# A change to a kernel

A Trainium2 kernel in raw Bass. Each change is traced through the code before it is run; then its result is given, and at the end why.

## The inputs

The reference program's inputs, by name, type and shape:

~~~text
dense_ctx: float32 [2048, 16]
ids: int32 [2048, 32]
tbl_0: float32 [125000, 16]
tbl_1: float32 [12500, 16]
tbl_2: float32 [1000, 16]
tbl_3: float32 [1250, 16]
tbl_4: float32 [12500, 16]
tbl_5: float32 [1000, 16]
tbl_6: float32 [1250, 16]
tbl_7: float32 [12500, 16]
tbl_8: float32 [1250, 16]
tbl_9: float32 [12500, 16]
tbl_10: float32 [1250, 16]
tbl_11: float32 [1250, 16]
tbl_12: float32 [1250, 16]
tbl_13: float32 [125000, 16]
tbl_14: float32 [1250, 16]
tbl_15: float32 [12500, 16]
tbl_16: float32 [12500, 16]
tbl_17: float32 [125000, 16]
tbl_18: float32 [12500, 16]
tbl_19: float32 [1250, 16]
tbl_20: float32 [1000, 16]
tbl_21: float32 [12500, 16]
tbl_22: float32 [1000, 16]
tbl_23: float32 [125000, 16]
tbl_24: float32 [12500, 16]
tbl_25: float32 [125000, 16]
tbl_26: float32 [12500, 16]
tbl_27: float32 [1250, 16]
tbl_28: float32 [12500, 16]
tbl_29: float32 [1000, 16]
tbl_30: float32 [125000, 16]
tbl_31: float32 [125000, 16]
W_top1: float32 [208, 512]
b_top1: float32 [512]
W_top2: float32 [512, 256]
b_top2: float32 [256]
W_top3: float32 [256, 1]
L0_rec_W0: float32 [32, 32, 64]
L0_rec_W1: float32 [32, 64, 64]
L0_rec_W2: float32 [32, 64, 64]
~~~

## The kernel

This version passes the check below.

~~~python
import concourse.bass as bass
from concourse import mybir
from contextlib import ExitStack
F32 = mybir.dt.float32
I32 = mybir.dt.int32
ALU = mybir.AluOpType
ACT = mybir.ActivationFunctionType
AX = mybir.AxisListType
P = 128
B, M, D, H = 2048, 32, 16, 64
NLAYER = 3
TILES = B // P
STEPS = 2 * TILES
CH = 512
DC = CH // P
COLS = 2 * CH
QUAD = 32
FB = 8
WIN = 8
ROWS = P + FB
ROWS_DMAS = 5
TCOLS = D * P
A_TILES = 4
B_TILES = WIN - A_TILES
GROUPS = ((0, 2), (2, 2))
NA, NB_ = 3, 2
POOL_TILES = {1: (0, 2), 2: (4, 4)}
POOL_SLOT = {1: 4, 2: 0}
SLOT_TILES = 2
NSLOT = 4
SLOTS = {0: (("c", 0, 2), ("c", 2, 2)),
         1: (("x", 0, 2), ("x", 2, 2), ("x", 4, 2), ("x", 6, 2), ("s", 2, 2), ("s", 4, 2), ("s", 6, 2)),
         2: (("x", 0, 2), ("x", 2, 2), ("x", 4, 2), ("x", 6, 2), ("s", 0, 2), ("s", 2, 2))}
X_SLOTS = 4
TR_SLOT = {1: 5, 2: 2}
TURN = {0: 1, 2: 2, **{s: (s + 3) // 2 for s in range(3, STEPS - 4, 2)}}
IDS = 4
F1, F2 = 512, 256
NB = B // CH
ORDER = [(0, 0), (0, 1)]
for _s in range(STEPS + 1):
    ORDER += [(1, _s)] if _s < STEPS else []
    ORDER += [(0, _s + 1)] if 1 <= _s < STEPS - 1 else []
    ORDER += [(2, _s - 1)] if _s >= 1 else []
RUN = {run: n for n, run in enumerate(ORDER)}
FIRST_SLOT = {run: sum(len(SLOTS[layer]) for layer, _ in ORDER[:n]) for n, run in enumerate(ORDER)}
def x_slots_end(layer, s):
    return FIRST_SLOT[layer, s] + X_SLOTS
def slots_end(layer, s):
    return FIRST_SLOT[layer, s] + len(SLOTS[layer])
def turned(s):
    return 1 + sum(at < s for at in TURN)
def row_field(r):
    return r % FB + FB * (r // QUAD % (M // FB))
PARTNER_BLOCKS = tuple((g, lo, hi, shift) for g in range(P // QUAD)
                       for lo, hi, shift in ((0, g, 0), (g, P // QUAD, 1)) if lo < hi)
def partner_row(p):
    g, i, u = p // QUAD, p // FB % (QUAD // FB), p % FB
    return QUAD * i + FB + u - (i >= g)
def cin(nc, dense_t, ids, tables, w_top1, b_top1, w_top2, b_top2, w_top3, w0_pair, w0_swap,
        w0_own, w1, w2, rows_dram, z_dram, out):
    ctx = ExitStack()
    with ctx:
        def sb(name, shape, dt=F32):
            return ctx.enter_context(nc.sbuf_tensor(name, shape, dt))
        def ps(name, shape):
            return ctx.enter_context(nc.psum_tensor(name, shape, F32))
        def sem(name):
            return ctx.enter_context(nc.semaphore(name))
        ident = sb("ident", [P, P])
        ids_sb = sb("ids_sb", [P, IDS, M], I32)
        emb = [sb(f"emb{q}", [P, M, D]) for q in range(2)]
        x0t = sb("x0t", [P, M // FB, P])
        partner = sb("partner", [P, 2, CH])
        squares = sb("squares", [M, 2, CH])
        rep_a = [sb(f"rep_a{n}", [P, A_TILES, COLS]) for n in range(NA)]
        rep_b = [sb(f"rep_b{n}", [P, B_TILES, COLS]) for n in range(NB_)]
        slots = [sb(f"slot{n}", [P, 2, SLOT_TILES, CH]) for n in range(NSLOT)]
        pool_prod = {layer: sb(f"pool_prod{layer}", [P, 2, n, CH]) for layer, (_, n) in POOL_TILES.items()}
        x_sb = {layer: sb(f"x_sb{layer}", [P, 2, CH]) for layer in (1, 2)}
        s_sb = {layer: sb(f"s_sb{layer}", [P, 2, CH]) for layer in (1, 2)}
        relu01 = sb("relu01", [P, P, D])
        relu2 = sb("relu2", [P, P, D])
        z01 = sb("z01", [P, P])
        z2 = sb("z2", [P, P])
        w0_sb = sb("w0_sb", [P, A_TILES, H])
        w0_own_sb = sb("w0_own_sb", [M, H])
        w12_sb = [sb(f"w{n}_sb", [P, 2 * WIN, H]) for n in (1, 2)]
        b1_sb = sb("b1_sb", [P, F1 // P])
        b2_sb = sb("b2_sb", [P, F2 // P])
        wt3 = sb("wt3", [P, F2 // P])
        w0_swap_sb = relu2[:, :, :].rearrange("p b d -> p (b d)")[:, 0:A_TILES * H]\
            .rearrange("p (t k) -> p t k", k=H)
        flat = [rep_a[n][:, :, :].rearrange("p a b -> p (a b)") for n in range(NA)]
        z_all = flat[2][:, 0:2 * B].rearrange("p (l n) -> p l n", l=2)
        flat_b = rep_b[0][:, :, :].rearrange("p a b -> p (a b)")
        wt1 = [flat_b[:, F1 * n:F1 * (n + 1)] for n in range(2)]
        wt2 = flat_b[:, 2 * F1:2 * F1 + 4 * F2].rearrange("p (t n) -> p t n", t=F1 // P)
        h1 = [flat[n // 2][:, 2 * B // 2 * (n % 2):2 * B // 2 * (n % 2 + 1)].rearrange("p (t c) -> p t c", t=F1 // P)
              for n in range(NB)]
        h2 = [pool_prod[2][:, :, :, :].rearrange("p c t n -> p (c t) n")[:, 2 * n:2 * n + 2, :] for n in range(NB)]
        y_sb = x_sb[1][:, 0, :]
        acc = [ps(f"acc{n}", [P, CH]) for n in range(2)]
        x_ps = ps("x_ps", [P, 2, CH])
        s_ps = ps("s_ps", [P, 2, CH])
        tr = ps("tr", [P, 2, CH])
        partner_ps = [s_ps if s == 1 else tr for s in range(STEPS)]
        mlp_banks = [bank[:, c, :] for bank in (tr, x_ps, s_ps) for c in range(2)]
        ids_in = [sem(f"ids_in{n}") for n in range(IDS)]
        weights_in = sem("weights_in")
        w0_in = sem("w0_in")
        w0_summed = sem("w0_summed")
        ident_made = sem("ident_made")
        gathered = [sem(f"gathered{q}") for q in range(2)]
        transposed = sem("transposed")
        x0t_ready = sem("x0t_ready")
        rows_stored = sem("rows_stored")
        partner_in = sem("partner_in")
        partner_shown = sem("partner_shown")
        squared = sem("squared")
        rep_a_in = [[sem(f"rep_a{n}_in{g}") for g in range(len(GROUPS))] for n in range(NA)]
        rep_b_in = [[sem(f"rep_b{n}_in{g}") for g in range(len(GROUPS))] for n in range(NB_)]
        slot_full = sem("slot_full")
        slot_used = sem("slot_used")
        pool_full = {layer: sem(f"pool_full{layer}") for layer in (1, 2)}
        pool_used = {layer: sem(f"pool_used{layer}") for layer in (1, 2)}
        x_kept = {layer: sem(f"x_kept{layer}") for layer in (1, 2)}
        s_kept = {layer: sem(f"s_kept{layer}") for layer in (1, 2)}
        x_ready = {layer: sem(f"x_ready{layer}") for layer in (1, 2)}
        s_ready = {layer: sem(f"s_ready{layer}") for layer in (1, 2)}
        relu01_kept = [sem(f"relu{layer}_kept") for layer in range(2)]
        relu2_kept = sem("relu2_kept")
        z01_summed = sem("z01_summed")
        z2_summed = sem("z2_summed")
        z01_stored = sem("z01_stored")
        z2_stored = sem("z2_stored")
        mlp_in = sem("mlp_in")
        wt2_in = sem("wt2_in")
        z_early_in = sem("z_early_in")
        z_late_in = sem("z_late_in")
        mlp_full = sem("mlp_full")
        mlp_out = sem("mlp_out")
        y_stored = sem("y_stored")
        block = ctx.enter_context(nc.Block())
        def rep_tiles(s, t, n):
            if t < A_TILES:
                return rep_a[s % NA][:, t:t + n, :].rearrange("p t (c n) -> p c t n", c=2)
            return rep_b[s % NB_][:, t - A_TILES:t - A_TILES + n, :].rearrange("p t (c n) -> p c t n", c=2)
        def partner_rows(s, lo, hi, shift):
            return bass.AP(tensor=rows_dram.tensor,
                           offset=(ROWS * (s // 2 % 2) + QUAD * lo + FB - shift) * TCOLS + COLS * (s % 2),
                           ap=[[QUAD * TCOLS, hi - lo], [TCOLS, FB], [1, COLS]])
        @block.sync
        def _(sp):
            def load_ids(i):
                if i >= IDS:
                    sp.wait_ge(gathered[i % 2], 16 * M * ((i - IDS) // 2 + 1))
                sp.dma_start(ids_sb[:, i % IDS, :], ids[bass.ts(i, P), :]).then_inc(ids_in[i % IDS], 16)
            def store_rows(i):
                if i >= 2:
                    for s in (2 * i - 4, 2 * i - 3):
                        sp.wait_ge(partner_in, 16 * len(PARTNER_BLOCKS) * (s + 1))
                        for g in range(len(GROUPS)):
                            sp.wait_ge(rep_a_in[s % NA][g], 16 * (s // NA + 1))
                            sp.wait_ge(rep_b_in[s % NB_][g], 16 * (s // NB_ + 1))
                sp.wait_ge(x0t_ready, i + 1)
                for n in range(QUAD // FB):
                    sp.dma_start(bass.AP(tensor=rows_dram.tensor, offset=(ROWS * (i % 2) + FB * n) * TCOLS,
                                         ap=[[P, P], [QUAD * TCOLS, M // FB], [1, P]]),
                                 x0t[:, :, :]).then_inc(rows_stored, 16)
                sp.dma_start(bass.AP(tensor=rows_dram.tensor, offset=(ROWS * (i % 2) + P) * TCOLS,
                                     ap=[[P, P], [1, P]]), x0t[:, 0, :]).then_inc(rows_stored, 16)
            def windows(s, t, n):
                return bass.AP(tensor=rows_dram.tensor,
                               offset=(ROWS * (s // 2 % 2) + t) * TCOLS + COLS * (s % 2),
                               ap=[[TCOLS, P], [TCOLS, n], [1, COLS]])
            def load_a(s, g):
                t, n = GROUPS[g]
                sp.dma_start(rep_a[s % NA][:, t:t + n, :], windows(s, t, n)).then_inc(rep_a_in[s % NA][g], 16)
            def load_b(s):
                for g, (t, n) in enumerate(GROUPS):
                    sp.dma_start(rep_b[s % NB_][:, t:t + n, :], windows(s, A_TILES + t, n))\
                        .then_inc(rep_b_in[s % NB_][g], 16)
            def load_partner(s):
                if s > 0:
                    sp.wait_ge(rows_stored, 16 * ROWS_DMAS * (s // 2 + 1))
                    sp.wait_ge(partner_shown, s)
                    sp.wait_ge(squared, s)
                for g, lo, hi, shift in PARTNER_BLOCKS:
                    sp.dma_start(partner[QUAD * g + FB * lo:QUAD * g + FB * hi, :, :]
                                 .rearrange("p c n -> p (c n)"), partner_rows(s, lo, hi, shift))\
                        .then_inc(partner_in, 16)
            def store_z01(i):
                sp.wait_ge(z01_summed, i + 1)
                sp.dma_start(z_dram[0, :, bass.ts(i, P)], z01[:, :]).then_inc(z01_stored, 16)
            def store_z2(j):
                sp.wait_ge(z2_summed, j + 1)
                for half in range(2):
                    sp.dma_start(z_dram[1, 0:H, bass.ts(2 * j + half, P)], z2[H * half:H * half + H, :])\
                        .then_inc(z2_stored, 16)
            for i in range(IDS):
                load_ids(i)
            sp.dma_start(w0_sb[:, :, :], w0_pair).then_inc(w0_in, 16)
            sp.dma_start(w0_swap_sb, w0_swap).then_inc(w0_in, 16)
            sp.dma_start(w0_own_sb[:, :], w0_own).then_inc(w0_in, 16)
            for n, w in enumerate((w1, w2)):
                sp.dma_start(w12_sb[n][:, :, :], w).then_inc(weights_in, 16)
            sp.dma_start(b1_sb[:, :], b_top1.rearrange("(t p) -> p t", p=P),
                         allow_slow_non_contiguous=True).then_inc(weights_in, 16)
            sp.dma_start(b2_sb[:, :], b_top2.rearrange("(t p) -> p t", p=P),
                         allow_slow_non_contiguous=True).then_inc(weights_in, 16)
            sp.dma_start(wt3[:, :], w_top3.rearrange("(t p) o -> p (t o)", p=P),
                         allow_slow_non_contiguous=True).then_inc(weights_in, 16)
            store_rows(0)
            sp.wait_ge(rows_stored, 16 * ROWS_DMAS)
            for g in range(len(GROUPS)):
                load_a(0, g)
            load_partner(1)
            for g in range(len(GROUPS)):
                load_a(1, g)
            for s in range(2):
                load_b(s)
            for s in range(STEPS - 1):
                if s >= 3 and s + 2 < STEPS:
                    load_partner(s + 2)
                if s % 2 == 0 and s >= 2:
                    store_z01(s // 2 - 1)
                if s % 4 == 1 and s >= 5:
                    store_z2((s - 5) // 4)
                if s in TURN:
                    store_rows(TURN[s])
                if s < 3:
                    load_partner(s + 2)
                if s >= 1:
                    sp.wait_ge(slot_full, x_slots_end(2, s - 1))
                    sp.wait_ge(pool_full[2], s)
                    load_b(s + 1)
                if s + 2 < STEPS:
                    for g in range(len(GROUPS)):
                        if s >= 1:
                            sp.wait_ge(slot_full, x_slots_end(2, s - 1) + g + 1)
                        load_a(s + 2, g)
                if s % 2 == 0 and s // 2 + IDS < TILES:
                    load_ids(s // 2 + IDS)
            sp.wait_ge(slot_full, slots_end(2, STEPS - 3))
            sp.dma_start(z_all[H:H + D, 1, :], dense_t).then_inc(mlp_in, 16)
            early = 3 * CH
            sp.wait_ge(z01_stored, 16 * early // P)
            sp.wait_ge(z2_stored, 16 * early // P)
            sp.dma_start(z_all[:, 0, 0:early], z_dram[0, :, 0:early]).then_inc(z_early_in, 16)
            sp.dma_start(z_all[0:H, 1, 0:early], z_dram[1, 0:H, 0:early]).then_inc(z_early_in, 16)
            sp.wait_ge(slot_full, x_slots_end(2, STEPS - 2))
            sp.wait_ge(pool_full[2], STEPS - 1)
            sp.dma_start(wt1[0], w_top1[0:2 * H, :]).then_inc(mlp_in, 16)
            sp.dma_start(wt1[1][0:H + D, :], w_top1[2 * H:, :]).then_inc(mlp_in, 16)
            sp.dma_start(wt2, w_top2.rearrange("(t p) n -> p t n", p=P)).then_inc(wt2_in, 16)
            store_z01(TILES - 1)
            sp.wait_ge(z01_stored, 16 * TILES)
            sp.dma_start(z_all[:, 0, early:], z_dram[0, :, early:]).then_inc(z_late_in, 16)
            store_z2(TILES // 2 - 1)
            sp.wait_ge(z2_stored, 16 * TILES)
            sp.dma_start(z_all[0:H, 1, early:], z_dram[1, 0:H, early:]).then_inc(z_late_in, 16)
            sp.wait_ge(mlp_out, NB * (F1 // P + F2 // P) + 1)
            sp.dma_start(out.rearrange("(n c) o -> n (c o)", c=CH), y_sb[0:P:P // NB, :]).then_inc(y_stored, 16)
            sp.wait_ge(y_stored, 16)
        @block.gpsimd
        def _(pool):
            def gather(i, ms):
                pool.wait_ge(ids_in[i % IDS], 16 * (i // IDS + 1))
                if i >= 2:
                    pool.wait_ge(transposed, i - 1)
                for m in ms:
                    nc.gpsimd.indirect_dma_start(
                        emb[i % 2][:, m, :], None, tables[m][:, :],
                        bass.IndirectOffsetOnAxis(ap=ids_sb[:, i % IDS, m:m + 1], axis=0),
                    ).then_inc(gathered[i % 2], 16)
            def gather_half(n):
                if n < 2 * TILES:
                    gather(n // 2, range(M // 2 * (n % 2), M // 2 * (n % 2 + 1)))
            def products(layer, s):
                t, n = POOL_TILES[layer]
                if layer == 1:
                    pool.wait_ge(rep_a_in[s % NA][0], 16 * (s // NA + 1))
                else:
                    for g in range(len(GROUPS)):
                        pool.wait_ge(rep_b_in[s % NB_][g], 16 * (s // NB_ + 1))
                pool.wait_ge(s_kept[layer], s + 1)
                if s > 0:
                    pool.wait_ge(pool_used[layer], s)
                nc.gpsimd.tensor_tensor(
                    pool_prod[layer][:, :, :, :],
                    s_sb[layer][:, :, :].unsqueeze(2).broadcast_to([P, 2, n, CH]),
                    rep_tiles(s, t, n), ALU.mult).then_inc(pool_full[layer], 1)
            nc.gpsimd.memset(ident[:, :], 0.0).then_inc(ident_made, 1)
            pool.wait_ge(ident_made, 1)
            nc.gpsimd.affine_select(out=ident[:, :], in_=ident[:, :], compare_op=ALU.not_equal, fill=1.0,
                                    base=0, pattern=[[-1, P]], channel_multiplier=1).then_inc(ident_made, 1)
            gather(0, range(M))
            gather(1, range(M))
            products(1, 0)
            gather_half(4)
            for s in range(STEPS):
                if s + 1 < STEPS:
                    products(1, s + 1)
                products(2, s)
                gather_half(s + 5)
        @block.vector
        def _(dve):
            def product(layer, s, k):
                n = FIRST_SLOT[layer, s] + k
                of, t, width = SLOTS[layer][k]
                if n >= NSLOT:
                    dve.wait_ge(slot_used, n - NSLOT + 1)
                if of == "c":
                    dve.wait_ge(partner_shown, s + 1)
                    dve.wait_ge(rep_a_in[s % NA][k], 16 * (s // NA + 1))
                    x = partner_ps[s]
                elif of == "x":
                    if layer == 1 and t >= A_TILES:
                        dve.wait_ge(rep_b_in[s % NB_][(t - A_TILES) // 2], 16 * (s // NB_ + 1))
                    dve.wait_ge(x_ready[layer], s + 1)
                    x = x_ps
                else:
                    dve.wait_ge(s_ready[layer], s + 1)
                    x = s_ps
                nc.vector.tensor_tensor(slots[n % NSLOT][:, :, 0:width, :],
                                        x[:, :, :].unsqueeze(2).broadcast_to([P, 2, width, CH]),
                                        rep_tiles(s, t, width), ALU.mult).then_inc(slot_full, 1)
            def sum01(i):
                dve.wait_ge(relu01_kept[0], 2 * i + 2)
                dve.wait_ge(relu01_kept[1], 2 * i + 2)
                if i > 0:
                    dve.wait_ge(z01_stored, 16 * i)
                nc.vector.tensor_reduce(z01[:, :], relu01[:, :, :], AX.X, ALU.add).then_inc(z01_summed, 1)
            def sum2(j):
                dve.wait_ge(relu2_kept, 4 * j + 4)
                if j > 0:
                    dve.wait_ge(z2_stored, 32 * j)
                nc.vector.tensor_reduce(z2[:, :], relu2[:, :, :], AX.X, ALU.add).then_inc(z2_summed, 1)
            dve.wait_ge(w0_in, 16 * 3)
            nc.vector.tensor_tensor(w0_sb[:, :, :], w0_sb[:, :, :], w0_swap_sb, ALU.add).then_inc(w0_summed, 1)
            for s in range(2):
                for k in range(len(SLOTS[0])):
                    product(0, s, k)
            for s in range(STEPS + 1):
                if s < STEPS:
                    for k in range(X_SLOTS):
                        product(1, s, k)
                if s % 2 == 0 and s >= 2:
                    sum01(s // 2 - 1)
                if s % 4 == 1 and s >= 5:
                    sum2((s - 5) // 4)
                if s < STEPS:
                    for k in range(X_SLOTS, len(SLOTS[1])):
                        product(1, s, k)
                if 1 <= s < STEPS - 1:
                    for k in range(len(SLOTS[0])):
                        product(0, s + 1, k)
                if s >= 1:
                    for k in range(len(SLOTS[2])):
                        product(2, s - 1, k)
            sum2(TILES // 2 - 1)
        @block.tensor
        def _(pe):
            def transpose(i, after):
                pe.wait_ge(gathered[i % 2], 16 * M * (i // 2 + 1))
                if after is not None:
                    pe.wait_ge(slot_full, slots_end(0, after))
                for j in range(M // FB):
                    of = emb[i % 2][:, FB * j:FB * (j + 1), :].rearrange("p m d -> p (m d)")
                    last = nc.tensor.transpose(tr[:, 0, P * j:P * (j + 1)], of, ident[:, :])
                last.then_inc(transposed, 1)
            def pair_tile(bank, weight, moving, start, stop):
                for c in range(2):
                    last = nc.tensor.matmul(bank[H * c:H * c + H, :], weight, moving[:, c, :],
                                            start=start, stop=stop)
                return last
            def take_bank(layer, s):
                n = RUN[layer, s]
                if n >= 2:
                    earlier, at = ORDER[n - 2]
                    if earlier < 2:
                        pe.wait_ge(x_kept[earlier + 1], at + 1)
                    else:
                        pe.wait_ge(relu2_kept, at + 1)
                return acc[n % 2]
            def layer_of(layer, s, turn=None, after=None):
                bank = take_bank(layer, s)
                weights = w12_sb[layer - 1] if layer else w0_sb
                first = True
                if layer == 0:
                    pe.wait_ge(squared, s + 1)
                    pair_tile(bank, w0_own_sb[:, :], squares, True, False)
                    first = False
                for k, (of, t, width) in enumerate(SLOTS[layer]):
                    if turn is not None and k == TR_SLOT[layer]:
                        transpose(turn, after)
                    if layer and k == POOL_SLOT[layer]:
                        tp, n = POOL_TILES[layer]
                        pe.wait_ge(pool_full[layer], s + 1)
                        for j in range(n):
                            last = pair_tile(bank, weights[:, WIN + tp + j, :], pool_prod[layer][:, :, j, :],
                                             first, False)
                            first = False
                        last.then_inc(pool_used[layer], 1)
                    at = FIRST_SLOT[layer, s] + k
                    pe.wait_ge(slot_full, at + 1)
                    for j in range(width):
                        w = t + j + (WIN if of == "s" else 0)
                        last = pair_tile(bank, weights[:, w, :], slots[at % NSLOT][:, :, j, :], first,
                                         (k, j) == (len(SLOTS[layer]) - 1, width - 1))
                        first = False
                    last.then_inc(slot_used, 1)
            pe.wait_ge(ident_made, 2)
            transpose(0, None)
            pe.wait_ge(w0_summed, 1)
            layer_of(0, 0)
            layer_of(0, 1)
            pe.wait_ge(weights_in, 16 * 5)
            for s in range(STEPS + 1):
                if s < STEPS:
                    layer_of(1, s, TURN[0] if s == 0 else None, 0)
                if 1 <= s < STEPS - 1:
                    layer_of(0, s + 1)
                if s >= 1:
                    layer_of(2, s - 1, TURN.get(s), s + 1)
            pe.wait_ge(mlp_in, 16 * 3)
            pe.wait_ge(z_early_in, 32)
            u = 0
            nbank = len(mlp_banks)
            for n in range(NB):
                cols = slice(CH * n, CH * (n + 1))
                if n == NB - 1:
                    pe.wait_ge(z_late_in, 32)
                for t in range(F1 // P):
                    if u >= nbank:
                        pe.wait_ge(mlp_out, u - nbank + 1)
                    nc.tensor.matmul(mlp_banks[u % nbank], wt1[0][:, P * t:P * (t + 1)], z_all[:, 0, cols],
                                     start=True, stop=False)
                    nc.tensor.matmul(mlp_banks[u % nbank], wt1[1][0:H + D, P * t:P * (t + 1)],
                                     z_all[0:H + D, 1, cols], start=False, stop=True).then_inc(mlp_full, 1)
                    u += 1
            pe.wait_ge(wt2_in, 16)
            for n in range(NB):
                for t in range(F2 // P):
                    pe.wait_ge(mlp_out, max(u - nbank + 1, (n + 1) * (F1 // P)))
                    for q in range(F1 // P):
                        last = nc.tensor.matmul(mlp_banks[u % nbank], wt2[:, q, P * t:P * (t + 1)], h1[n][:, q, :],
                                                start=(q == 0), stop=(q == F1 // P - 1))
                    last.then_inc(mlp_full, 1)
                    u += 1
            pe.wait_ge(mlp_out, u)
            for q in range(F2 // P):
                for n in range(NB):
                    last = nc.tensor.matmul(mlp_banks[0][32 * n:32 * n + 1, :], wt3[:, q:q + 1],
                                            h2[n][:, q, :], start=(q == 0), stop=(q == F2 // P - 1))
            last.then_inc(mlp_full, 1)
        @block.scalar
        def _(act):
            def take_x0t(i):
                act.wait_ge(transposed, i + 1)
                if i > 0:
                    act.wait_ge(rows_stored, 16 * ROWS_DMAS * i)
                nc.scalar.activation(x0t[:, :, :].rearrange("p j b -> p (j b)"), tr[:, 0, :], ACT.Copy)\
                    .then_inc(x0t_ready, 1)
            def show_partner(s):
                act.wait_ge(partner_in, 16 * len(PARTNER_BLOCKS) * (s + 1))
                if s != 1:
                    act.wait_ge(x0t_ready, turned(s - 1))
                if s >= 2:
                    act.wait_ge(slot_full, slots_end(0, 0 if s == 2 else s - 1))
                nc.scalar.activation(partner_ps[s][:, :, :], partner[:, :, :], ACT.Copy).then_inc(partner_shown, 1)
            def square(s):
                act.wait_ge(partner_in, 16 * len(PARTNER_BLOCKS) * (s + 1))
                if s >= 1:
                    act.wait_ge(slot_used, FIRST_SLOT[0, s - 1] + 1)
                nc.scalar.activation(squares[:, :, :], partner[0:M, :, :], ACT.Square).then_inc(squared, 1)
            def keep_x(layer, s):
                act.wait_ge(slot_used, slots_end(layer - 1, s))
                if layer == 2:
                    act.wait_ge(pool_used[1], s + 1)
                if s > 0:
                    act.wait_ge(x_ready[layer], s)
                    act.wait_ge(s_kept[layer], s)
                    act.wait_ge(relu01_kept[layer - 1], s)
                bank = acc[RUN[layer - 1, s] % 2]
                for c in range(2):
                    for half in range(2):
                        last = nc.scalar.activation(x_sb[layer][H * half:H * half + H, c, :],
                                                    bank[H * c:H * c + H, :], ACT.Relu)
                last.then_inc(x_kept[layer], 1)
            def keep_s(layer, s):
                act.wait_ge(x_kept[layer], s + 1)
                if s > 0:
                    act.wait_ge(pool_full[layer], s)
                    act.wait_ge(s_ready[layer], s)
                for quad in range(P // QUAD):
                    of = QUAD * (quad ^ 1)
                    last = nc.scalar.activation(s_sb[layer][QUAD * quad:QUAD * (quad + 1), :, :],
                                                x_sb[layer][of:of + QUAD, :, :], ACT.Copy)
                last.then_inc(s_kept[layer], 1)
            def show_x(layer, s, after):
                act.wait_ge(x_kept[layer], s + 1)
                if after is not None:
                    act.wait_ge(slot_full, x_slots_end(*after))
                nc.scalar.activation(x_ps[:, :, :], x_sb[layer][:, :, :], ACT.Copy).then_inc(x_ready[layer], 1)
            def show_s(layer, s, after):
                act.wait_ge(s_kept[layer], s + 1)
                if after is not None:
                    act.wait_ge(slot_full, slots_end(*after))
                nc.scalar.activation(s_ps[:, :, :], s_sb[layer][:, :, :], ACT.Copy).then_inc(s_ready[layer], 1)
            def keep_relu01(layer, s):
                act.wait_ge(x_kept[layer + 1], s + 1)
                if layer == 0 and s % 2 == 0 and s > 0:
                    act.wait_ge(z01_summed, s // 2)
                d = 2 * (s % 2) * DC
                nc.scalar.activation(
                    relu01[H * layer:H * layer + H, :, d:d + 2 * DC].rearrange("k b d -> k d b"),
                    x_sb[layer + 1][0:H, :, :].rearrange("k c (d b) -> k (c d) b", d=DC), ACT.Copy)\
                    .then_inc(relu01_kept[layer], 1)
            def keep_relu2(s):
                half = s // 2 % 2
                act.wait_ge(slot_used, slots_end(2, s))
                if s % 4 == 0 and s > 0:
                    act.wait_ge(z2_summed, s // 4)
                elif s == 0:
                    act.wait_ge(w0_summed, 1)
                bank = acc[RUN[2, s] % 2]
                for c in range(2):
                    d = (2 * (s % 2) + c) * DC
                    last = nc.scalar.activation(
                        relu2[H * half:H * half + H, :, d:d + DC].rearrange("k b d -> k d b"),
                        bank[H * c:H * c + H, :].rearrange("k (d b) -> k d b", d=DC), ACT.Relu)
                last.then_inc(relu2_kept, 1)
            take_x0t(0)
            act.wait_ge(rows_stored, 16 * ROWS_DMAS)
            for g, lo, hi, shift in PARTNER_BLOCKS:
                act.dma_start(partner[QUAD * g + FB * lo:QUAD * g + FB * hi, :, :].rearrange("p c n -> p (c n)"),
                              partner_rows(0, lo, hi, shift)).then_inc(partner_in, 16)
            show_partner(0)
            square(0)
            show_partner(1)
            square(1)
            keep_x(1, 0)
            show_x(1, 0, None)
            keep_s(1, 0)
            keep_relu01(0, 0)
            show_s(1, 0, (0, 1))
            keep_x(1, 1)
            keep_s(1, 1)
            take_x0t(1)
            show_x(1, 1, (1, 0))
            keep_x(2, 0)
            keep_s(2, 0)
            keep_relu01(1, 0)
            show_s(1, 1, (1, 0))
            for s in range(1, STEPS + 1):
                if s >= 2:
                    keep_relu2(s - 2)
                if s + 1 < STEPS:
                    show_partner(s + 1)
                    square(s + 1)
                show_x(2, s - 1, (1, s) if s < STEPS else (2, s - 2))
                if s < STEPS:
                    keep_relu01(0, s)
                show_s(2, s - 1, (1, s) if s < STEPS else (2, s - 2))
                if s < STEPS:
                    keep_x(2, s)
                if s + 1 < STEPS:
                    keep_x(1, s + 1)
                    keep_s(1, s + 1)
                if s in TURN:
                    take_x0t(TURN[s])
                if s + 1 < STEPS:
                    show_x(1, s + 1, (2, s - 1))
                if s < STEPS:
                    keep_s(2, s)
                    keep_relu01(1, s)
                if s + 1 < STEPS:
                    show_s(1, s + 1, (2, s - 1))
            keep_relu2(STEPS - 1)
            act.wait_ge(weights_in, 16 * 5)
            act.wait_ge(pool_used[2], STEPS)
            u = 0
            for bias, hidden, width in ((b1_sb, h1, F1), (b2_sb, h2, F2)):
                for n in range(NB):
                    for t in range(width // P):
                        act.wait_ge(mlp_full, u + 1)
                        nc.scalar.activation(hidden[n][:, t, :], mlp_banks[u % len(mlp_banks)], ACT.Relu,
                                             bias=bias[:, t:t + 1]).then_inc(mlp_out, 1)
                        u += 1
            act.wait_ge(mlp_full, u + 1)
            for n in range(NB):
                last = nc.scalar.activation(y_sb[32 * n:32 * n + 1, :], mlp_banks[0][32 * n:32 * n + 1, :], ACT.Copy)
            last.then_inc(mlp_out, 1)
def kernel(**inputs):
    import numpy as np
    import concourse.bacc as bacc
    from concourse import mybir as mb
    from concourse.bass_utils import run_bass_kernel_spmd
    w0 = np.asarray(inputs["L0_rec_W0"])
    window = row_field(np.arange(P)[:, None] + np.arange(WIN)[None, :])
    mine = row_field(partner_row(np.arange(P)))
    first, both = {}, np.zeros((P, A_TILES, 2), np.int64)
    zero = np.concatenate([w0.reshape(M * M, H), np.zeros((1, H), w0.dtype)])
    for t in range(A_TILES):
        for p in range(P):
            a, b = int(mine[p]), int(window[p, t])
            seen = first.setdefault((min(a, b), max(a, b)), (p, t)) != (p, t)
            both[p, t] = (M * M, M * M) if seen else (M * a + b, M * b + a)
    as_is = np.broadcast_to(np.arange(P)[:, None] % H, window.shape)
    swapped = (as_is + QUAD) % H
    windows = np.concatenate([window, window], axis=1)
    of = np.concatenate([as_is, swapped], axis=1)
    named = {
        "dense_t": np.ascontiguousarray(np.asarray(inputs["dense_ctx"]).T),
        "ids": np.ascontiguousarray(inputs["ids"]),
        **{f"tbl_{n}": np.ascontiguousarray(inputs[f"tbl_{n}"]) for n in range(M)},
        **{k: np.ascontiguousarray(inputs[k]) for k in ("W_top1", "b_top1", "W_top2", "b_top2", "W_top3")},
        "w0_pair": np.ascontiguousarray(zero[both[:, :, 0]]),
        "w0_swap": np.ascontiguousarray(zero[both[:, :, 1]]),
        "w0_own": np.ascontiguousarray(w0[mine[0:M], mine[0:M]]),
        "W1": np.ascontiguousarray(np.asarray(inputs["L0_rec_W1"])[windows, of]),
        "W2": np.ascontiguousarray(np.asarray(inputs["L0_rec_W2"])[windows, of]),
    }
    nc = bacc.Bacc("TRN2", target_bir_lowering=False, num_devices=1)
    args = {k: nc.dram_tensor(f"in_{k}", a.shape, mb.dt.from_np(a.dtype), kind="ExternalInput").ap()
            for k, a in named.items()}
    rows_dram = nc.dram_tensor("rows_dram", (2, ROWS, TCOLS), mb.dt.float32, kind="Internal").ap()
    z_dram = nc.dram_tensor("z_dram", (2, P, B), mb.dt.float32, kind="Internal").ap()
    out = nc.dram_tensor("out_y", (B, 1), mb.dt.float32, kind="ExternalOutput").ap()
    cin(nc, args["dense_t"], args["ids"], [args[f"tbl_{n}"] for n in range(M)], args["W_top1"],
        args["b_top1"], args["W_top2"], args["b_top2"], args["W_top3"], args["w0_pair"], args["w0_swap"],
        args["w0_own"], args["W1"], args["W2"], rows_dram, z_dram, out)
    r = run_bass_kernel_spmd(nc, [{f"in_{k}": a for k, a in named.items()}], core_ids=[0])
    return r.results[0]["out_y"]
~~~

## The check

Each version is built for the chip and then run in the instruction-level simulator with its race detector on. The run must end, and the outputs must be finite and agree with the reference within bounds. A version can fail by a data race, a semaphore race, a deadlock, NaN or inf, wrong values, a read of memory that it has not written, or a refusal by the build. The simulator fills memory that was never written with NaN and refuses most reads of bytes that still belong to an earlier tile.

## Change 1, to the kernel above

~~~diff
--- before.py
+++ after.py
@@ -19,7 +19,7 @@
 WIN = 8
 ROWS = P + FB
 ROWS_DMAS = 5
-TCOLS = D * P
+DRAM_STEPS = 4
 A_TILES = 4
 B_TILES = WIN - A_TILES
 GROUPS = ((0, 2), (2, 2))
@@ -35,6 +35,7 @@
 TR_SLOT = {1: 5, 2: 2}
 TURN = {0: 1, 2: 2, **{s: (s + 3) // 2 for s in range(3, STEPS - 4, 2)}}
 IDS = 4
+FIRST_ON_ACT = 4
 F1, F2 = 512, 256
 NB = B // CH
 ORDER = [(0, 0), (0, 1)]
@@ -70,7 +71,7 @@
         ident = sb("ident", [P, P])
         ids_sb = sb("ids_sb", [P, IDS, M], I32)
         emb = [sb(f"emb{q}", [P, M, D]) for q in range(2)]
-        x0t = sb("x0t", [P, M // FB, P])
+        x0t = sb("x0t", [H, 2, M // FB, P])
         partner = sb("partner", [P, 2, CH])
         squares = sb("squares", [M, 2, CH])
         rep_a = [sb(f"rep_a{n}", [P, A_TILES, COLS]) for n in range(NA)]
@@ -114,7 +115,7 @@
         gathered = [sem(f"gathered{q}") for q in range(2)]
         transposed = sem("transposed")
         x0t_ready = sem("x0t_ready")
-        rows_stored = sem("rows_stored")
+        rows_stored = [sem(f"rows_stored{n}") for n in range(2)]
         partner_in = sem("partner_in")
         partner_shown = sem("partner_shown")
         squared = sem("squared")
@@ -148,32 +149,32 @@
             return rep_b[s % NB_][:, t - A_TILES:t - A_TILES + n, :].rearrange("p t (c n) -> p c t n", c=2)
         def partner_rows(s, lo, hi, shift):
             return bass.AP(tensor=rows_dram.tensor,
-                           offset=(ROWS * (s // 2 % 2) + QUAD * lo + FB - shift) * TCOLS + COLS * (s % 2),
-                           ap=[[QUAD * TCOLS, hi - lo], [TCOLS, FB], [1, COLS]])
+                           offset=(ROWS * (s % DRAM_STEPS) + QUAD * lo + FB - shift) * COLS,
+                           ap=[[QUAD * COLS, hi - lo], [COLS, FB], [1, COLS]])
         @block.sync
         def _(sp):
             def load_ids(i):
                 if i >= IDS:
                     sp.wait_ge(gathered[i % 2], 16 * M * ((i - IDS) // 2 + 1))
                 sp.dma_start(ids_sb[:, i % IDS, :], ids[bass.ts(i, P), :]).then_inc(ids_in[i % IDS], 16)
-            def store_rows(i):
-                if i >= 2:
-                    for s in (2 * i - 4, 2 * i - 3):
-                        sp.wait_ge(partner_in, 16 * len(PARTNER_BLOCKS) * (s + 1))
-                        for g in range(len(GROUPS)):
-                            sp.wait_ge(rep_a_in[s % NA][g], 16 * (s // NA + 1))
-                            sp.wait_ge(rep_b_in[s % NB_][g], 16 * (s // NB_ + 1))
-                sp.wait_ge(x0t_ready, i + 1)
+            def store_rows(s):
+                if s >= DRAM_STEPS:
+                    at = s - DRAM_STEPS
+                    sp.wait_ge(partner_in, 16 * len(PARTNER_BLOCKS) * (at + 1))
+                    for g in range(len(GROUPS)):
+                        sp.wait_ge(rep_a_in[at % NA][g], 16 * (at // NA + 1))
+                        sp.wait_ge(rep_b_in[at % NB_][g], 16 * (at // NB_ + 1))
+                sp.wait_ge(x0t_ready, s // 2 + 1)
+                of = x0t[:, s % 2, :, :]
                 for n in range(QUAD // FB):
-                    sp.dma_start(bass.AP(tensor=rows_dram.tensor, offset=(ROWS * (i % 2) + FB * n) * TCOLS,
-                                         ap=[[P, P], [QUAD * TCOLS, M // FB], [1, P]]),
-                                 x0t[:, :, :]).then_inc(rows_stored, 16)
-                sp.dma_start(bass.AP(tensor=rows_dram.tensor, offset=(ROWS * (i % 2) + P) * TCOLS,
-                                     ap=[[P, P], [1, P]]), x0t[:, 0, :]).then_inc(rows_stored, 16)
+                    sp.dma_start(bass.AP(tensor=rows_dram.tensor,
+                                         offset=(ROWS * (s % DRAM_STEPS) + FB * n) * COLS,
+                                         ap=[[P, H], [QUAD * COLS, M // FB], [1, P]]), of).then_inc(rows_stored[s % 2], 16)
+                sp.dma_start(bass.AP(tensor=rows_dram.tensor, offset=(ROWS * (s % DRAM_STEPS) + P) * COLS,
+                                     ap=[[P, H], [1, P]]), of[:, 0, :]).then_inc(rows_stored[s % 2], 16)
             def windows(s, t, n):
-                return bass.AP(tensor=rows_dram.tensor,
-                               offset=(ROWS * (s // 2 % 2) + t) * TCOLS + COLS * (s % 2),
-                               ap=[[TCOLS, P], [TCOLS, n], [1, COLS]])
+                return bass.AP(tensor=rows_dram.tensor, offset=(ROWS * (s % DRAM_STEPS) + t) * COLS,
+                               ap=[[COLS, P], [COLS, n], [1, COLS]])
             def load_a(s, g):
                 t, n = GROUPS[g]
                 sp.dma_start(rep_a[s % NA][:, t:t + n, :], windows(s, t, n)).then_inc(rep_a_in[s % NA][g], 16)
@@ -182,11 +183,11 @@
                     sp.dma_start(rep_b[s % NB_][:, t:t + n, :], windows(s, A_TILES + t, n))\
                         .then_inc(rep_b_in[s % NB_][g], 16)
             def load_partner(s):
+                sp.wait_ge(rows_stored[s % 2], 16 * ROWS_DMAS * (s // 2 + 1))
                 if s > 0:
-                    sp.wait_ge(rows_stored, 16 * ROWS_DMAS * (s // 2 + 1))
                     sp.wait_ge(partner_shown, s)
                     sp.wait_ge(squared, s)
-                for g, lo, hi, shift in PARTNER_BLOCKS:
+                for g, lo, hi, shift in PARTNER_BLOCKS if s > 0 else PARTNER_BLOCKS[FIRST_ON_ACT:]:
                     sp.dma_start(partner[QUAD * g + FB * lo:QUAD * g + FB * hi, :, :]
                                  .rearrange("p c n -> p (c n)"), partner_rows(s, lo, hi, shift))\
                         .then_inc(partner_in, 16)
@@ -212,10 +213,11 @@
             sp.dma_start(wt3[:, :], w_top3.rearrange("(t p) o -> p (t o)", p=P),
                          allow_slow_non_contiguous=True).then_inc(weights_in, 16)
             store_rows(0)
-            sp.wait_ge(rows_stored, 16 * ROWS_DMAS)
+            load_partner(0)
             for g in range(len(GROUPS)):
                 load_a(0, g)
-            load_partner(1)
+            store_rows(1)
+            sp.wait_ge(rows_stored[1], 16 * ROWS_DMAS)
             for g in range(len(GROUPS)):
                 load_a(1, g)
             for s in range(2):
@@ -228,7 +230,8 @@
                 if s % 4 == 1 and s >= 5:
                     store_z2((s - 5) // 4)
                 if s in TURN:
-                    store_rows(TURN[s])
+                    store_rows(2 * TURN[s])
+                    store_rows(2 * TURN[s] + 1)
                 if s < 3:
                     load_partner(s + 2)
                 if s >= 1:
@@ -366,9 +369,11 @@
                 pe.wait_ge(gathered[i % 2], 16 * M * (i // 2 + 1))
                 if after is not None:
                     pe.wait_ge(slot_full, slots_end(0, after))
+                of = emb[i % 2][:, :, :].rearrange("p m d -> p (m d)")
                 for j in range(M // FB):
-                    of = emb[i % 2][:, FB * j:FB * (j + 1), :].rearrange("p m d -> p (m d)")
-                    last = nc.tensor.transpose(tr[:, 0, P * j:P * (j + 1)], of, ident[:, :])
+                    for half in range(2):
+                        last = nc.tensor.transpose(tr[0:H, half, P * j:P * (j + 1)],
+                                                   of[:, P * j + half:P * (j + 1):2], ident[:, :])
                 last.then_inc(transposed, 1)
             def pair_tile(bank, weight, moving, start, stop):
                 for c in range(2):
@@ -460,8 +465,9 @@
             def take_x0t(i):
                 act.wait_ge(transposed, i + 1)
                 if i > 0:
-                    act.wait_ge(rows_stored, 16 * ROWS_DMAS * i)
-                nc.scalar.activation(x0t[:, :, :].rearrange("p j b -> p (j b)"), tr[:, 0, :], ACT.Copy)\
+                    for half in range(2):
+                        act.wait_ge(rows_stored[half], 16 * ROWS_DMAS * i)
+                nc.scalar.activation(x0t[:, :, :, :].rearrange("p h j b -> p h (j b)"), tr[0:H, :, :], ACT.Copy)\
                     .then_inc(x0t_ready, 1)
             def show_partner(s):
                 act.wait_ge(partner_in, 16 * len(PARTNER_BLOCKS) * (s + 1))
@@ -533,12 +539,18 @@
                         bank[H * c:H * c + H, :].rearrange("k (d b) -> k d b", d=DC), ACT.Relu)
                 last.then_inc(relu2_kept, 1)
             take_x0t(0)
-            act.wait_ge(rows_stored, 16 * ROWS_DMAS)
-            for g, lo, hi, shift in PARTNER_BLOCKS:
+            act.wait_ge(rows_stored[0], 16 * ROWS_DMAS)
+            for g, lo, hi, shift in PARTNER_BLOCKS[0:FIRST_ON_ACT]:
                 act.dma_start(partner[QUAD * g + FB * lo:QUAD * g + FB * hi, :, :].rearrange("p c n -> p (c n)"),
                               partner_rows(0, lo, hi, shift)).then_inc(partner_in, 16)
             show_partner(0)
             square(0)
+            act.wait_ge(rows_stored[1], 16 * ROWS_DMAS)
+            act.wait_ge(partner_shown, 1)
+            act.wait_ge(squared, 1)
+            for g, lo, hi, shift in PARTNER_BLOCKS:
+                act.dma_start(partner[QUAD * g + FB * lo:QUAD * g + FB * hi, :, :].rearrange("p c n -> p (c n)"),
+                              partner_rows(1, lo, hi, shift)).then_inc(partner_in, 16)
             show_partner(1)
             square(1)
             keep_x(1, 0)
@@ -626,7 +638,7 @@
     nc = bacc.Bacc("TRN2", target_bir_lowering=False, num_devices=1)
     args = {k: nc.dram_tensor(f"in_{k}", a.shape, mb.dt.from_np(a.dtype), kind="ExternalInput").ap()
             for k, a in named.items()}
-    rows_dram = nc.dram_tensor("rows_dram", (2, ROWS, TCOLS), mb.dt.float32, kind="Internal").ap()
+    rows_dram = nc.dram_tensor("rows_dram", (DRAM_STEPS, ROWS, COLS), mb.dt.float32, kind="Internal").ap()
     z_dram = nc.dram_tensor("z_dram", (2, P, B), mb.dt.float32, kind="Internal").ap()
     out = nc.dram_tensor("out_y", (B, 1), mb.dt.float32, kind="ExternalOutput").ap()
     cin(nc, args["dense_t"], args["ids"], [args[f"tbl_{n}"] for n in range(M)], args["W_top1"],
~~~

### Trace

**Step 1, the diff in order.**
- Constants: `TCOLS` (2048) goes; `DRAM_STEPS = 4` and `FIRST_ON_ACT = 4` come.
- `x0t`: [128,4,128] becomes [64,2,4,128].
- `rows_stored`: one semaphore becomes two, by step parity.
- `partner_rows`, `windows`: row pitch 1024, slot `s % 4`.
- `store_rows`: called per step, with five DMAs from one half of `x0t`.
- `load_partner`: the rows wait now covers s=0 too; step 0 issues blocks 4 onward.
- SP prologue: `load_partner(0)` is added, `load_partner(1)` goes, `store_rows(1)` and a wait are added.
- SP loop: two stores per turn.
- PE `transpose`: eight 64-row transposes into both banks of `tr`.
- ACT `take_x0t`: both parities waited on, both banks copied.
- ACT prologue: blocks 0..3 of step 0, all of step 1.
- `rows_dram`: (4,136,1024).

**Step 2, leftover names.** `TCOLS` stood in `partner_rows`, `store_rows`, `windows` and the `rows_dram` shape; all four are rewritten. Each `rows_stored` use is now indexed: `load_partner`, the prologue, `take_x0t` and `store_rows`.

**Step 3, do the transposes carry the right elements?** Columns `P*j+half : P*(j+1) : 2` run 0..126 for half 0 and 1..127 for half 1, 64 each (ceil(127/2)=64). The output `tr[0:H, half, P*j:P*(j+1)]` is [64,128], in one 2 KiB bank, starting at partition 0. Partition h holds column 2h+half, so field u = h//8 and d = 2(h%8)+half. The Trainium skill's TensorE page gives `out = in.T @ identity`, so in [128,64] against ident [128,128] gives [64,128]. The eight outputs are disjoint and none accumulates, so bits cleared by a later transpose in the bank harm nothing.

**Step 4, does the new d order break the result?** Even steps now hold d=0,2,..,14, odd steps d=1,3,..,15. Before, they held 0..7 and 8..15. Partner, squares and windows of one step all come from the same DRAM slot, so products pair equal d. No weight depends on d. `keep_relu01` and `keep_relu2` fill 16 positions over two steps, and `tensor_reduce` sums all 16. Only the order of an fp32 sum changes, so the values agree.

**Step 5, DRAM layout.** The store's partition h goes to h*128 = (h//8)*1024 + (h%8)*128, which is row u, column block h%8. Adding `FB*n` and `QUAD*COLS*j` gives row 32j+8n+u, field 8j+u, matching `row_field`. Rows 0..127 come from four DMAs, 128..135 from the fifth. The last window reads row 127+7=134. The highest store address is (136*3+128)*1024+63*128+127 = 557055, and the tensor has 4*136*1024 = 557056 elements. It is in bounds, and every row read has a writer.

**Step 6, are DRAM slots reused too early?** At SP s=0, steps 2 and 3 go to fresh slots. At s=2, `store_rows(4)` and `(5)` wait for partner_in 112 and 224, and for both groups of rep_a and rep_b of steps 0 and 1. At s=5 steps 8 and 9 wait for readers of 4 and 5: load_a(5) was issued at s=3, load_b(5) at s=4, load_partner(5) at s=3. All precede, so no cycle forms. At s=27, steps 30 and 31 wait for 26 and 27: load_b(27) was issued at s=26. Live steps s+1 and s+2 occupy the other two slots.

**Step 7, are rows present before each read?** load_a(0) follows `load_partner(0)`, which waits rows_stored[0]>=80. load_a(1) and both load_b follow the [1]>=80 wait. load_partner(2) waits [0]>=160, supplied by `store_rows(2)` above it. load_partner(3) at s=1 waits [1]>=160. load_partner(4) at s=2 waits [0]>=240, load_partner(5) at s=3 waits [1]>=240. load_partner(31) at s=29 waits 80*16, complete with step 31 stored at s=27. Each load_a(s+2) sits after its load_partner on SP.

**Step 8, can later stores fill an earlier count?** The DMA page says that only the full count proves landing when transfers share a semaphore. Stores 2 and 3 need x0t_ready>=2, and `take_x0t(1)` first waits both parities >=80. The same gate stands at every i, so only five DMAs of one step are open per semaphore. This also protects `x0t` from being overwritten while a store reads it.

**Step 9, partner_in from two issuers.** PARTNER_BLOCKS has 1+2+2+2 = 7 entries. ACT issues four and SP three for step 0, on disjoint partitions; 112 requires all seven. Step 1 on ACT waits partner_shown>=1 and squared>=1, both incremented by the activations that read `partner`, and rows_stored[1]>=80. Its increments start only after 112 was met. SP's load_partner(2) waits shown>=2 and squared>=2, after 224. No count is met by a mixture.

**Step 10, the second bank of `tr`.** Could PE now strike tr half 1 while it is read? `transpose(1)` waits slot_full >= slots_end(0,0)=2, and both those products read both banks. That in turn implies show_partner(0), which waited x0t_ready>=1. transpose(2) uses after=3, transpose(3) after=4; show_partner(4) waits turned(3)=3. ACT rewrites tr only after x0t_ready, which the two-bank copy increments. The old waits span both banks.

**Step 11, start-up progress.** SP: store 0, partner blocks, load_a(0), store 1, needing only x0t_ready>=1. ACT then gets rows_stored[1], loads step 1 and shows it in `s_ps`. PE reaches transpose(1) at slot 5 of layer_of(1,0); that slot group needs show_s(1,0), which waits slots_end(0,1), supplied by step 1. take_x0t(1) precedes SP's store_rows(2). No circle.

**Step 12, space and operands.** x0t grows from 2048 to 4096 bytes per partition. The total comes to 199968 bytes against about 212992. ACT copies [64,2,512] PSUM to SBUF, fp32, which is legal. The DMA shapes are [64,4,128] on both sides, with partitions from dim 0. The one builder-dependent item is the stepped slice whose stop is not a whole number of steps from its start; ordinary slicing gives 64.

**Step 13, forecast.** No fault was found. The riskiest new access is the reuse of `partner` by ACT's own step 1 DMAs, closed by `act.wait_ge(partner_shown, 1)` and `act.wait_ge(squared, 1)`. Next is the x0t overwrite, closed by the two rows_stored waits in `take_x0t`. The kernel is expected to pass.

Verdict before the run: it passes the check (chance of passing: 88 in 100).

### Result

The version passed the check.

## Why change 1 passed

A near version failed with a semaphore race:

~~~text
SemaphoreRace: SP (I-103) waits for semaphore $112 rows_stored >= 240, which can be met by SP (I-90) (incremented it to 176), SP (I-91) (incremented it to 192), SP (I-92) (incremented it to 208), SP (I-93) (incremented it to 224), SP (I-94) (incremented it to 240) and also by SP (I-96) (incremented it to 256), SP (I-97) (incremented it to 272), SP (I-98) (incremented it to 288), SP (I-99) (incremented it to 304), SP (I-100) (incremented it to 320): on hardware the wait may pass after either.
~~~

From that version to this one (the hunks that bear on the fault; 3 others are left out):

~~~diff
--- before.py
+++ after.py
@@ -116,5 +116,5 @@
         transposed = sem("transposed")
         x0t_ready = sem("x0t_ready")
-        rows_stored = sem("rows_stored")
+        rows_stored = [sem(f"rows_stored{n}") for n in range(2)]
         partner_in = sem("partner_in")
         partner_shown = sem("partner_shown")
@@ -170,7 +170,7 @@
                     sp.dma_start(bass.AP(tensor=rows_dram.tensor,
                                          offset=(ROWS * (s % DRAM_STEPS) + FB * n) * COLS,
-                                         ap=[[P, H], [QUAD * COLS, M // FB], [1, P]]), of).then_inc(rows_stored, 16)
+                                         ap=[[P, H], [QUAD * COLS, M // FB], [1, P]]), of).then_inc(rows_stored[s % 2], 16)
                 sp.dma_start(bass.AP(tensor=rows_dram.tensor, offset=(ROWS * (s % DRAM_STEPS) + P) * COLS,
-                                     ap=[[P, H], [1, P]]), of[:, 0, :]).then_inc(rows_stored, 16)
+                                     ap=[[P, H], [1, P]]), of[:, 0, :]).then_inc(rows_stored[s % 2], 16)
             def windows(s, t, n):
                 return bass.AP(tensor=rows_dram.tensor, offset=(ROWS * (s % DRAM_STEPS) + t) * COLS,
@@ -184,5 +184,5 @@
                         .then_inc(rep_b_in[s % NB_][g], 16)
             def load_partner(s):
-                sp.wait_ge(rows_stored, 16 * ROWS_DMAS * (s + 1))
+                sp.wait_ge(rows_stored[s % 2], 16 * ROWS_DMAS * (s // 2 + 1))
                 if s > 0:
                     sp.wait_ge(partner_shown, s)
@@ -466,5 +466,6 @@
                 act.wait_ge(transposed, i + 1)
                 if i > 0:
-                    act.wait_ge(rows_stored, 16 * ROWS_DMAS * 2 * i)
+                    for half in range(2):
+                        act.wait_ge(rows_stored[half], 16 * ROWS_DMAS * i)
                 nc.scalar.activation(x0t[:, :, :, :].rearrange("p h j b -> p h (j b)"), tr[0:H, :, :], ACT.Copy)\
                     .then_inc(x0t_ready, 1)
~~~

The weakest place is `store_rows(2 * TURN[s])` followed at once by `store_rows(2 * TURN[s] + 1)`. Both wait for the same `x0t_ready` value, so ten DMAs can be in flight together.

In the near version all ten incremented one `rows_stored`. `load_partner(2)` waited for 16 * 5 * 3 = 240. The message lists I-90 to I-94, which raise the count to 240 (likely step 2's five), and I-96 to I-100, which raise it to 320 (likely step 3's). The wait could therefore pass on step 3's increments while step 2's rows were still landing.

The DMA page states the deciding rule: transfers finish independently, and when two in flight share a semaphore, the later one's completions can fill the earlier count.

Here `.then_inc(rows_stored[s % 2], 16)` separates the two steps, and `load_partner(2)` waits for `rows_stored[0]` >= 160. The next increments of that semaphore belong to step 4. They need `x0t_ready` >= 3, and `take_x0t(2)` first waits for 160 on both semaphores. Each count can then be met only by its own DMAs. The kernel before the change stored one batch tile as five DMAs, with the same kind of gate before the next, so one semaphore was enough.

On a chip. No chip run of this version is shown, and a pass in the simulator leaves that open.

The trace in hindsight. The forecast was right. Step 8 decided it: "only five DMAs of one step are open per semaphore", held by the two waits in `take_x0t`.

Step 6's "Live steps s+1 and s+2 occupy the other two slots" is false at s=2. Steps 4 and 5 are then being stored, so step s+2 = 4 is itself in a slot being written, slot 0; the other two slots hold steps 2 and 3. Reuse is still closed by the reader waits quoted there.

Step 12's "The DMA shapes are [64,4,128] on both sides" fails for the fifth store, which is [64,128] on both sides. Its total of 199968 bytes recounts correctly. The stepped slice rested on a guess about the builder, which the pass settles.

To carry over. When a change issues two batches of DMAs behind one gate, check whether a wait for the first batch can be filled by the second batch's increments of the same semaphore. If each batch has its own semaphore, also find the gate that holds back that semaphore's next batch.
